# A change to a kernel

A Trainium2 kernel in raw Bass. Each change is traced through the code before it is run; then its result is given, and at the end why.

## The inputs

From the reference program:

~~~python
kernel_name = 'mk_xattn_ffn_d2_seqx_r8_7a8386'
~~~

The reference program's inputs, by name, type and shape:

~~~text
x: float32 [8, 128, 128]
ctx_768: float32 [8, 128, 96]
L0_xattn_Wq: float32 [128, 512]
L0_xattn_Wk: float32 [96, 512]
L0_xattn_Wv: float32 [96, 512]
L0_xattn_Wo: float32 [512, 128]
L0_xattn_bo: float32 [128]
L0_ffn_Wg: float32 [128, 8]
L0_ffn_W1: float32 [8, 128, 256]
L0_ffn_W2: float32 [8, 128, 256]
L0_ffn_W3: float32 [8, 256, 128]
L1_xattn_Wq: float32 [128, 128]
L1_xattn_bq: float32 [128]
L1_xattn_Wk: float32 [96, 128]
L1_xattn_bk: float32 [128]
L1_xattn_Wv: float32 [96, 128]
L1_xattn_bv: float32 [128]
L1_xattn_Wo: float32 [128, 128]
L1_xattn_bo: float32 [128]
L1_ffn_k0: bool [256, 512]
L1_ffn_k1: bool [512, 512]
L1_ffn_k2: bool [512, 128]
L1_ffn_s0: float32 []
L1_ffn_s1: float32 []
L1_ffn_s2: float32 []
~~~

## The kernel

This version passes the check below. Parts that the changes do not touch are left out, as marked.

~~~python
from contextlib import ExitStack
import concourse.bass as bass
from concourse import mybir
F32 = mybir.dt.float32
F32R = mybir.dt.float32r
I32 = mybir.dt.int32
U32 = mybir.dt.uint32
U8 = mybir.dt.uint8
ALU = mybir.AluOpType
ACT = mybir.ActivationFunctionType
X = mybir.AxisListType.X
P = 128
NB = 8
NP = NB // 2
TG = 512
NT = NB * P // TG
C = 128
CK = 96
CK1 = CK + 1
H0, D0 = 8, 64
I0 = H0 * D0
NC0 = I0 // P
E = 8
HID = 256
NH = HID // P
H1, D1 = 16, 8
NG = 4
NS = 4
VW = 32
F1, F2 = 512, 512
EPS = 1e-5
RSQRT_SEED = 0x5F3759DF
def f32(ap):
    return ap.bitcast(F32)
def program(nc, a, out):
    with ExitStack() as ctx:
        def sb(name, shape, dt=F32):
            return ctx.enter_context(nc.sbuf_tensor(name, shape, dt))
        def sem(name):
            return ctx.enter_context(nc.semaphore(name))
        x_sb = sb("x_sb", [P, NB, C])
        ctx_sb = sb("ctx_sb", [P, NB, CK])
# ... lines 43 to 46 left out
        ctxT = sb("ctxT", [CK1, NB * P])
        ctxT_hi = sb("ctxT_hi", [CK1, NB * P], F32R)
        ctxT_lo = sb("ctxT_lo", [CK1, NB * P], F32R)
# ... lines 50 to 60 left out
        wq0, wk0, w12 = w_raw[:, 0, :], w_raw[0:CK, 1, :], w_raw
        wq0_hi = sb("wq0_hi", [C, I0], F32R)
        wq0_lo = sb("wq0_lo", [C, I0], F32R)
        wk0_hi = sb("wk0_hi", [CK1, I0], F32R)
        wk0_lo = sb("wk0_lo", [CK1, I0], F32R)
        wv0 = sb("wv0", [CK, I0])
        wo0 = sb("wo0", [P, NC0, C])
        bo0 = sb("bo0", [P, C])
        kT0 = sb("kT0", [P, NC0, NB * P])
        v0 = sb("v0", [P, NB, I0])
        qo = sb("qo", [P, 2, 2, 2 * I0])
        q_z = qo[:, 0].rearrange("p a (k n) -> p a k n", k=NC0)
        q0 = q_z[:, 0]
# ... lines 74 to 102 left out
        wv1 = sb("wv1", [CK1, C])
# ... lines 104 to 116 left out
        h_a = sb("h_a", [P, 2, NG, TG], F32R)
# ... lines 118 to 134 left out
        lgT = kT0[0:E, 3, :]
        v1 = v0[:, :, 0:C]
        v_a = qo[:, :, :, :].rearrange("p z a (b h d) -> p (z a b) h d", h=H1, d=VW)
        q_all = h_c[:, :, :, :].rearrange("p s k n -> p (s k n)").rearrange("p (g n) -> p g n", g=NG)
        top_w = probs[:, :, :, :].rearrange("p s h k -> p s (h k)")[:, :, 0:TG].rearrange("p s (g m) -> p s g m", g=NG)
        q_sh = h_a[:, 0, 0:2, :]
        p1T = probsT[:, :, :, :].rearrange("p a (r g) q -> p a r g q", r=2)
        h_b = k_st[:, :, :].rearrange("p (s g) (u n) -> p s (g u) n", s=2, u=2)
        D_ORDER = ([(0, 0, m) for m in range(4)] + [(1, 0, 0), (1, 0, 1), (1, 0, 2), (0, 1, 0), (0, 1, 1), (0, 1, 2),
# ... lines 144 to 147 left out
        ps = ctx.enter_context(nc.psum_tensor("ps", [P, 8, 512], F32))
        D_POOL = (0, 2, 8)
        D_BANK = (1, 0, 2, 3, 4, 5)
        ND = len(D_BANK)
        def lo_count(n):
            return sum((m in D_POOL) == (n in D_POOL) for m in range(n + 1))
        M0 = 6
        NK1 = 2 * NP
        LN_BANK = ((M0, 5), (4, M0 + 1), (3, M0 + 1), (0, M0 + 1))
        S_BANK, E_BANK, W_BANK = 0, 2, 4
        def q_bank(n):
            return n if n < NG else 5 + 2 * (n % 2)
        def t_bank(b):
            return 5 if b < NB - 1 else M0
        def o_cols(b):
            return (W_BANK, 0) if b < NB - 1 else (M0, P)
        ld_x, ld_ctx, ld_v0, ld_w0, ld_w1, ld_d = (sem(n) for n in ("ld_x", "ld_ctx", "ld_v0", "ld_w0", "ld_w1", "ld_d"))
        ld_up = [sem("ld_up0"), sem("ld_up1")]
        ld_down = [sem("ld_down0"), sem("ld_down1")]
        stored = sem("stored")
        const_ok, zeros_ok, split_w0, split_w1, masks = (sem(n) for n in (
            "const_ok", "zeros_ok", "split_w0", "split_w1", "masks"))
        pool_step = sem("pool_step")
        ctxT_ps, ctxT_f, ctxT_h, ctxT_ok = (sem(n) for n in ("ctxT_ps", "ctxT_f", "ctxT_h", "ctxT_ok"))
        k0_ps, k0_ok_a, k0_ok_v, v0_ps, v0_ok = (sem(n) for n in ("k0_ps", "k0_ok_a", "k0_ok_v", "v0_ps", "v0_ok"))
        ln_st, ln_mv, ln_nw, ln_seed, ln_rs, ln_nm, ln_xn, ln_ps, ln_hi, ln_lo = (sem(n) for n in (
            "ln_st", "ln_mv", "ln_nw", "ln_seed", "ln_rs", "ln_nm", "ln_xn", "ln_ps", "ln_hi", "ln_lo"))
        xb0, xb1 = sem("xb0"), sem("xb1")
        a_q_ps, a_qe, a_qo, a_s, a_max, a_exp, a_pt_ps, a_pt_v, a_pt_a, a_o, a_rs, a_norm, a_oT, a_wo, a_x = (
            sem("a_" + n) for n in ("q_ps", "qe", "qo", "s", "max", "exp", "pt_ps", "pt_v", "pt_a", "o", "rs", "norm",
                                    "oT", "wo", "x"))
# ... lines 179 to 189 left out
        A = a
        def stacked(ap):
            return ap[:, :].rearrange("c (h p d) -> c h p d", p=NS, d=D1)
        def repeated(ap):
            return ap[:, :].rearrange("c (h d) -> c h d", d=D1).unsqueeze(2).to_broadcast([ap.shape[0], H1, NS, D1])
        def row(ap, n):
            return ap.rearrange("(o c) -> o c", o=1).to_broadcast([n, ap.shape[0]])
        block = ctx.enter_context(nc.Block())
        @block.sync
        def _(sp):
            sp.dma_start(ctx_sb[:, :, :], A["ctx_768"].rearrange("b t c -> t b c")).then_inc(ld_ctx, 16)
            sp.dma_start(wv0[:, :], A["L0_xattn_Wv"]).then_inc(ld_v0, 16)
            sp.dma_start(x_sb[:, :, :], A["x"].rearrange("b t c -> t b c")).then_inc(ld_x, 16)
            for dst, src in ((wk0, A["L0_xattn_Wk"]), (wq0, A["L0_xattn_Wq"]),
                             (wo0[:, :, :], A["L0_xattn_Wo"].rearrange("(k p) c -> p k c", p=P)),
                             (bo0[:, :], row(A["L0_xattn_bo"], P)), (wg[:, :], A["L0_ffn_Wg"])):
                sp.dma_start(dst, src).then_inc(ld_w0, 16)
            for dst, src in ((wq1[:, :], A["L1_xattn_Wq"]), (wk1[0:CK, :], A["L1_xattn_Wk"]),
                             (wk1[CK:CK1, :], row(A["L1_xattn_bk"], 1)), (wv1[0:CK, :], A["L1_xattn_Wv"]),
                             (wv1[CK:CK1, :], row(A["L1_xattn_bv"], 1)), (bq1[:, :], row(A["L1_xattn_bq"], 2)),
                             (wo1[:, :], A["L1_xattn_Wo"]), (bo1[:, :], row(A["L1_xattn_bo"], P))):
                sp.dma_start(dst, src).then_inc(ld_w1, 16)
            for dst, src in ((k0_i[:, :, :], A["L1_ffn_k0"].rearrange("(k p) c -> p k c", p=P)),
                             (k1_i[:, :, :], A["L1_ffn_k1"].rearrange("(k p) c -> p k c", p=P)),
                             (k2_i[:, :, :], A["L1_ffn_k2"].rearrange("(k p) c -> p k c", p=P)),
                             (scale[:, 0:1], row(A["L1_ffn_s0"], P)), (scale[:, 1:2], row(A["L1_ffn_s1"], P)),
                             (scale[:, 2:3], row(A["L1_ffn_s2"], P))):
                sp.dma_start(dst, src).then_inc(ld_d, 16)
            def load_up(e, buf):
                sp.dma_start(w12[:, buf, 0:HID], A["L0_ffn_W1"][bass.ds(e, 1)].rearrange("o p h -> p (o h)")).then_inc(ld_up[buf], 16)
                sp.dma_start(w12[:, buf, HID:2 * HID], A["L0_ffn_W2"][bass.ds(e, 1)].rearrange("o p h -> p (o h)")).then_inc(ld_up[buf], 16)
            def load_down(e, buf):
                sp.dma_start(w3[:, buf, :, :], A["L0_ffn_W3"][bass.ds(e, 1)].rearrange("o (k p) c -> p (o k) c", p=P)).then_inc(ld_down[buf], 16)
            sp.wait_ge(split_w0, 2)
            for buf in range(2):
                load_up(buf, buf)
                load_down(buf, buf)
            with sp.Fori(1, E // 2) as i:
                for buf in range(2):
                    sp.wait_ge(b_lo, i * 2 + (buf - 1))
                    load_up(i * 2 + buf, buf)
                    sp.wait_ge(b_y, i * 4 + (2 * buf - 2))
                    load_down(i * 2 + buf, buf)
            for t in range(NT):
                sp.wait_ge(d_x, t + 1)
                sp.dma_start(out[t * 4:t * 4 + 4].rearrange("b t c -> t b c"),
                             fin[:, t, :].rearrange("p (b c) -> p b c", c=C)).then_inc(stored, 16)
            sp.wait_ge(stored, 16 * NT)
        @block.gpsimd
        def _(pool):
            step = [0]
            def chain(ins):
                step[0] += 1
                ins.then_inc(pool_step, 1)
                pool.wait_ge(pool_step, step[0])
            def ln_root(s, t):
                pool.wait_ge(ln_seed, s)
                bs = slice(4 * t, 4 * t + 4)
                v, y, h, z = ve[:, bs], rs[:, bs], nt[:, bs], nu[:, bs]
                chain(pool.tensor_tensor(h, y, y, ALU.mult))
                chain(pool.tensor_tensor(h, h, v, ALU.mult))
                chain(pool.tensor_scalar(z, h, -10.0 / 3, None, ALU.add))
                chain(pool.tensor_tensor(z, z, h, ALU.mult))
                chain(pool.tensor_scalar(z, z, 5.0, None, ALU.add))
                chain(pool.tensor_tensor(y, z, y, ALU.mult))
                chain(pool.tensor_tensor(h, y, y, ALU.mult))
                chain(pool.tensor_tensor(h, h, v, ALU.mult))
                chain(pool.tensor_scalar(h, h, -0.5 * 0.375 ** 3, 1.5 * 0.375, ALU.mult, ALU.add))
                pool.tensor_tensor(y, h, y, ALU.mult).then_inc(ln_rs, 1)
            def ln_scale(s, t):
                pool.wait_ge(ln_rs, s)
                for b in range(4 * t, 4 * t + 4):
                    pool.tensor_scalar(xn[:, b, :], x_sb[:, b, :], meanvar[:, b, 0:1], rs[:, b:b + 1],
                                       ALU.subtract, ALU.mult).then_inc(ln_xn, 1)
            pool.memset(f32(ones[:, :]), 1.0).then_inc(const_ok, 1)
            chain(pool.memset(ident[:, :], 0.0))
            chain(pool.memset(zero[:, :], 0.0))
            pool.affine_select(out=ident[:, :], in_=ident[:, :], compare_op=ALU.not_equal, fill=1.0, base=0,
                               pattern=[[-1, P]], channel_multiplier=1).then_inc(const_ok, 1)
            pool.wait_ge(const_ok, 2)
            pool.memset(ctxT[CK:CK1, :], 1.0).then_inc(const_ok, 1)
            pool.wait_ge(const_ok, 3)
            chain(pool.iota(iota_e[:, :, :], [[0, NB], [1, E]], base=0, channel_multiplier=0,
                            allow_small_or_imprecise_dtypes=True))
            pool.iota(row_i[:, :], [[0, 1]], base=0, channel_multiplier=1).then_inc(const_ok, 1)
            pool.wait_ge(ld_w0, 16 * 5)
            for w, hi, lo in ((wk0, wk0_hi, wk0_lo), (wq0, wq0_hi, wq0_lo)):
                rows = w.shape[0]
                chain(pool.tensor_copy(hi[0:rows, :], w))
                pool.tensor_tensor(lo[0:rows, :], w, f32(hi[0:rows, :]), ALU.subtract).then_inc(split_w0, 1)
            pool.wait_ge(ld_x, 16)
            for b in range(NB):
                pool.wait_ge(ln_xn, b + 1)
                pool.tensor_tensor(x_sb[:, b, :], x_sb[:, b, :], bo0[:, :], ALU.add).then_inc(xb0, 1)
            pool.wait_ge(ld_w1, 16 * 8)
            def split_repeated(w, hi, lo):
                chain(pool.tensor_copy(stacked(hi), repeated(w)))
                chain(pool.tensor_tensor(stacked(lo), repeated(w), stacked(f32(hi)), ALU.subtract))
                chain(pool.memset(stacked(f32(hi))[:, :, NS - 1, :], 0.0))
                pool.memset(stacked(f32(lo))[:, :, NS - 1, :], 0.0).then_inc(split_w1, 1)
            pool.wait_ge(k0_ps, NC0 * NT)
            split_repeated(wk1, wk1_hi, wk1_lo)
            pool.wait_ge(split_w1, 1)
# ... lines 293 to 295 left out
            def split_expert(e, buf):
# ... lines 297 to 301 left out
                pool.wait_ge(b_hi, e + 1)
                pool.tensor_tensor(w12_lo[:, buf, :], w12[:, buf, :], f32(w12_hi[:, buf, :]), ALU.subtract).then_inc(b_lo, 1)
            split_expert(0, 0)
            split_expert(1, 1)
            pool.wait_ge(ld_d, 16 * 6)
            pool.tensor_scalar(d1_w[:, :, :], k1_u[:, :, :], 2.0, -1.0, ALU.mult, ALU.add).then_inc(d_w, 1)
            pool.tensor_scalar(d2_w[:, :, :], k2_u[:, :, :], 2.0, -1.0, ALU.mult, ALU.add).then_inc(d_w, 1)
            pool.wait_ge(a_q_ps, 2 * NP)
            split_repeated(wq1, wq1_hi, wq1_lo)
            ln_root(1, 0)
# ... lines 312 to 317 left out
            chain(pool.memset(v_a[:, :, :, D1:D1 + 1], 1.0))
            pool.wait_ge(v1_ok, NT)
            pool.tensor_copy(v_a[:, :, :, 0:D1], v1.rearrange("p b (h d) -> p b h d", d=D1)).then_inc(c_v, 1)
            for b in range(NB):
                if b == 4:
                    ln_root(2, 1)
                    pool.wait_ge(ln_rs, 2)
                    chain(pool.tensor_tensor(nm[:, 4:NB], meanvar[:, 4:NB, 0], rs[:, 4:NB], ALU.mult))
                    pool.tensor_scalar(nm[:, 4:NB], nm[:, 4:NB], -1.0, None, ALU.mult).then_inc(ln_nm, 1)
                pool.wait_ge(ln_xn, 2 * NB + b + 1)
                pool.tensor_tensor(x_sb[:, b, :], x_sb[:, b, :], bo1[:, :], ALU.add).then_inc(xb1, 1)
            ln_root(3, 0)
            ln_scale(3, 0)
            for n in D_POOL:
# ... lines 332 to 334 left out
                h = h_at[layer, t]
                pool.tensor_tensor(h[:, 1, m, :], relu[:, n % ND, :], f32(h[:, 0, m, :]), ALU.subtract).then_inc(d_lo_p, 1)
        @block.tensor
        def _(pe):
            def keep_clock(n, bank):
                for _ in range(2 * n):
                    pe.matmul(ps[:, bank, 0:P], ones[:, 0:1].to_broadcast([P, P]), ones[:, :], start=True, stop=True)
            def split3(dst, w_hi, w_lo, x_hi, x_lo, start=True, stop=True):
                pe.matmul(dst, w_hi, x_hi, start=start, stop=False)
                pe.matmul(dst, w_hi, x_lo, start=False, stop=False)
                return pe.matmul(dst, w_lo, x_hi, start=False, stop=stop)
            def ln_transposes(s, t):
                for k in range(4):
                    pe.wait_ge(ln_xn, NB * s + 4 * t + k + 1)
                    ins = pe.transpose(ps[:, LN_BANK[s][t], k * P:(k + 1) * P], xn[:, 4 * t + k, :], ident[:, :])
                ins.then_inc(ln_ps, 1)
            pe.wait_ge(const_ok, 1)
            keep_clock(8, 7)
            pe.wait_ge(const_ok, 2)
            pe.wait_ge(ld_ctx, 16)
            for b in range(NB):
                ins = pe.transpose(ps[0:CK, b // 4, (b % 4) * P:(b % 4 + 1) * P], ctx_sb[:, b, :], ident[:, :])
                if b % 4 == 3:
                    ins.then_inc(ctxT_ps, 1)
            pe.wait_ge(ld_v0, 16)
            for b in range(NB):
                pe.wait_ge(ctxT_f, b // 4 + 1)
                if b >= 2:
                    pe.wait_ge(v0_ok, b - 1)
                pe.matmul(ps[:, 4 + b % 2, :], ctxT[0:CK, b * P:(b + 1) * P], wv0[:, :],
                          start=True, stop=True).then_inc(v0_ps, 1)
            def k0_keys(t, k, bank):
                sl = slice(t * TG, (t + 1) * TG)
                split3(ps[:, bank, :], wk0_hi[0:CK, k * P:(k + 1) * P], wk0_lo[0:CK, k * P:(k + 1) * P],
                       ctxT_hi[0:CK, sl], ctxT_lo[0:CK, sl]).then_inc(k0_ps, 1)
            pe.wait_ge(split_w0, 1)
            pe.wait_ge(ctxT_ok, 1)
            for k in range(NC0):
                k0_keys(0, k, k)
                if k == 0:
                    ln_transposes(0, 0)
                if k == 2:
                    pe.wait_ge(v0_ok, NB)
                    ln_transposes(0, 1)
            pe.wait_ge(split_w0, 2)
            def a_queries(p):
                for m in range(2):
                    for k in (2 * m, 2 * m + 1):
                        ins = split3(ps[:, M0 + m, (k % 2) * 2 * P:(k % 2 + 1) * 2 * P],
                                     wq0_hi[:, k * P:(k + 1) * P], wq0_lo[:, k * P:(k + 1) * P],
                                     xT_hi[:, bass.ds(p * 2 * P, 2 * P)], xT_lo[:, bass.ds(p * 2 * P, 2 * P)])
                    ins.then_inc(a_q_ps, 1)
            def a_scores(p, j):
                for h in range(H0):
                    if j == 0 and h % 4 == 0:
                        pe.wait_ge(a_qe if h == 0 else a_qo, p + 1)
                    rows, k = slice(h % 2 * D0, (h % 2 + 1) * D0), h // 2
                    b = p * 2 + j
                    ins = pe.matmul(ps[:, 2 * j + h % 2, k * P:(k + 1) * P], q0[rows, k, j * P:(j + 1) * P],
                                    kT0[rows, k, b * P:(b + 1) * P], start=True, stop=True)
                ins.then_inc(a_s, 1)
            def a_probs_turn(p, j):
                pe.wait_ge(a_norm, p * 2 + j + 1)
                if j == 1:
                    pe.wait_ge(a_pt_a, p * 3 + 2)
                elif isinstance(p, int) and p == 0:
                    pe.wait_ge(k0_ok_v, 3)
                    pe.wait_ge(k0_ok_a, 3)
                for h in range(H0):
                    ins = pe.transpose(ps[:, 4 + h // 4, (h % 4) * P:(h % 4 + 1) * P], probs[:, j, h, :], ident[:, :])
                ins.then_inc(a_pt_ps, 1)
            def a_values(p, j):
                for h in range(H0):
                    if j == 1 and h == 0:
                        pe.wait_ge(a_pt_v, p + 1)
                    elif h % 4 == 0:
                        pe.wait_ge(a_pt_a, p * 3 + (2 * j + h // 4 + 1 - j))
                    rows = slice(h % 2 * D0, (h % 2 + 1) * D0)
                    ins = pe.matmul(ps[rows, M0 + j, (h // 2) * P:(h // 2 + 1) * P], v0[:, p * 2 + j, h * D0:(h + 1) * D0],
                                    probsT[:, j, h, :], start=True, stop=True)
                ins.then_inc(a_o, 1)
            def a_out(p, j, last):
                bank = (M0 if last else 4) + j
                pe.wait_ge(a_oT, p * 2 + j + 1)
                for k in range(NC0):
                    ins = pe.matmul(ps[:, bank, 0:C], oT[:, j, k * P:(k + 1) * P], wo0[:, k, :],
                                    start=(k == 0), stop=(k == NC0 - 1))
                ins.then_inc(a_wo, 1)
            def a_step(p, first, last):
                if not last:
                    if first:
                        pe.wait_ge(k0_ok_v, 5)
                    a_queries(p + 1)
                    if not first:
                        pe.wait_ge(a_x, p * 2)
                    a_probs_turn(p, 0)
                    a_scores(p + 1, 0)
                else:
                    pe.wait_ge(a_x, p * 2)
                    a_probs_turn(p, 0)
                    for t in range(NT):
                        for b in range(4):
                            bs = (4 * t + b) * P
                            ins = pe.matmul(ps[:, t, b * C:(b + 1) * C], ctxT[:, bs:bs + P], wv1[:, :],
                                            start=True, stop=True)
                        ins.then_inc(v1_ps, 1)
                a_probs_turn(p, 1)
                a_values(p, 0)
                if not last:
                    a_scores(p + 1, 1)
                a_values(p, 1)
                if last:
                    ln_transposes(1, 0)
                a_out(p, 0, last)
                a_out(p, 1, last)
            pe.wait_ge(ln_lo, 1)
            pe.wait_ge(ln_hi, 1)
            a_queries(0)
            pe.wait_ge(ctxT_ok, NT)
            k0_keys(1, 0, 4)
            pe.wait_ge(k0_ok_a, 2)
            pe.wait_ge(k0_ok_v, 2)
            a_scores(0, 0)
            pe.wait_ge(ln_lo, NT)
            pe.wait_ge(ln_hi, NT)
            k0_keys(1, 1, 5)
            a_scores(0, 1)
            k0_keys(1, 2, M0)
            k0_keys(1, 3, M0 + 1)
            a_step(0, True, False)
            for p in range(1, NP - 1):
                a_step(p, False, False)
            a_step(NP - 1, False, True)
# ... lines 468 to 474 left out
            def gate_logits(t):
                split3(ps[0:E, 5 - t, :], wg_hi[:, :], wg_lo[:, :],
                       xT_hi[:, t * TG:(t + 1) * TG], xT_lo[:, t * TG:(t + 1) * TG]).then_inc(g_T, 1)
            def b_hidden(q, buf, t, chunks=range(NH)):
                for c in chunks:
# ... lines 480 to 483 left out
                    for half, bank, s in ((0, c, b_h), (HID, 2 + c, b_g)):
                        w = slice(half + c * P, half + (c + 1) * P)
                        split3(ps[:, bank, :], w12_hi[:, buf, w], w12_lo[:, buf, w],
                               xT_hi[:, sl], xT_lo[:, sl]).then_inc(s, 1)
            def b_down(q, slot, buf, i):
                pe.wait_ge(ld_down[buf], i * 16 + 16)
# ... lines 490 to 704 left out
        def _(act):
            def table(function):
                act.activation(warm[:, :], zero[:, :], function)
            def ln_hi_copy(s, t):
                act.wait_ge(ln_ps, NT * s + t + 1)
                sl = slice(t * TG, (t + 1) * TG)
                act.activation(xT_hi[:, sl], ps[:, LN_BANK[s][t], :], ACT.Copy).then_inc(ln_hi, 1)
            for t in range(NT):
                act.wait_ge(ctxT_ps, t + 1)
                act.activation(ctxT[0:CK, t * TG:(t + 1) * TG], ps[0:CK, t, :], ACT.Copy).then_inc(ctxT_f, 1)
            act.wait_ge(const_ok, 3)
            act.wait_ge(ctxT_f, NT)
            for b in range(NB):
                act.wait_ge(v0_ps, b + 1)
                act.activation(v0[:, b, :], ps[:, 4 + b % 2, :], ACT.Copy).then_inc(v0_ok, 1)
                if b < NT:
                    sl = slice(b * TG, (b + 1) * TG)
                    act.activation(ctxT_hi[:, sl], ctxT[:, sl], ACT.Copy).then_inc(ctxT_h, 1)
            ln_hi_copy(0, 0)
            for k in (0, 2):
                act.wait_ge(k0_ps, k + 1)
                act.activation(kT0[:, k, 0:TG], ps[:, k, :], ACT.Copy).then_inc(k0_ok_a, 1)
            ln_hi_copy(0, 1)
            def a_query_copy(n):
                act.wait_ge(a_q_ps, n + 2)
                act.activation(q0[:, 2:4, :], ps[:, M0 + 1, :].rearrange("p (k t) -> p k t", k=2), ACT.Copy,
                               scale=D0 ** -0.5).then_inc(a_qo, 1)
            def a_exp_heads(p, j):
                act.wait_ge(a_max, p * 2 + j + 1)
                for h in range(H0):
                    ins = act.activation(probs[:, j, h, :], ps[:, 2 * j + h % 2, (h // 2) * P:(h // 2 + 1) * P], ACT.Exp,
                                         bias=negmax[:, j, h:h + 1], scale=1.0, accum_out=sums[:, j, h:h + 1])
                ins.then_inc(a_exp, 1)
            def a_oT_copy(p, j):
                act.wait_ge(a_o, p * 2 + j + 1)
                act.activation(oT[:, j, :], ps[:, M0 + j, :], ACT.Copy).then_inc(a_oT, 1)
            def a_probsT_copy(p, j):
                act.wait_ge(a_pt_ps, p * 2 + j + 1)
                for m in range(j, 2):
                    act.activation(probsT[:, j, 4 * m:4 * m + 4, :].rearrange("p h k -> p (h k)"), ps[:, 4 + m, :],
                                   ACT.Copy).then_inc(a_pt_a, 1)
            def a_step(p, last):
                if not last:
                    a_query_copy(p * 2 + 2)
                a_probsT_copy(p, 0)
                a_probsT_copy(p, 1)
                if not last:
                    a_exp_heads(p + 1, 0)
                a_oT_copy(p, 0)
                a_oT_copy(p, 1)
                if last:
                    for k in range(NT):
                        act.wait_ge(v1_ps, k + 1)
                        act.activation(v1[:, 4 * k:4 * k + 4, :], ps[:, k, :].rearrange("p (b c) -> p b c", c=C),
                                       ACT.Copy).then_inc(v1_ok, 1)
                    ln_hi_copy(1, 0)
                else:
                    a_exp_heads(p + 1, 1)
            a_query_copy(0)
            act.wait_ge(k0_ps, NC0 + 1)
            act.activation(kT0[:, 0, TG:2 * TG], ps[:, 4, :], ACT.Copy).then_inc(k0_ok_a, 1)
            a_exp_heads(0, 0)
            a_exp_heads(0, 1)
            with act.Fori(0, NP - 1) as p:
                a_step(p, False)
            a_step(NP - 1, True)
            table(ACT.Silu)
            def b_silu_step(q):
                for c in range(NH):
                    v = q * NH + c
                    act.wait_ge(b_h, v + 1)
                    if not (isinstance(q, int) and q == 0):
                        act.wait_ge(b_u, v - 1)
                    act.activation(silu[:, c, :], ps[:, c, :], ACT.Silu).then_inc(b_silu, 1)
            def k1_signed(i, m):
                act.wait_ge(k1_ps, i * 2 + (m + 1))
                act.activation(part[:, m, :], ps[:, M0 + m, :], ACT.Copy, scale=sign[:, 1:2]).then_inc(k1_part, 1)
            def gate_copy(t):
                act.wait_ge(g_T, t + 1)
                act.activation(lgT[:, t * TG:(t + 1) * TG], ps[0:E, 5 - t, :], ACT.Copy).then_inc(g_lT, 1)
            b_silu_step(0)
            ln_hi_copy(1, 1)
# ... lines 787 to 816 left out
            def c_exp_half(b, a):
                act.wait_ge(c_st, 2 * b + a + 1)
                act.activation(p1T[:, a, :, :, :].rearrange("p r g q -> p r (g q)"), ps[:, E_BANK:E_BANK + 2, :], ACT.Exp,
                               scale=D1 ** -0.5).then_inc(c_exp, 1)
# ... lines 821 to 877 left out
        def _(dve):
            nwt = [0]
            def ln_stats(b):
                dve.bn_stats(stats[:, b:b + 1, :].rearrange("p o s -> p (o s)") if isinstance(b, int) else
                             stats[:, bass.ds(b, 1), :].rearrange("p o s -> p (o s)"),
                             x_sb[:, b, :] if isinstance(b, int) else
                             x_sb[:, bass.ds(b, 1), :].rearrange("p o c -> p (o c)")).then_inc(ln_st, 1)
            def newton(ins):
                nwt[0] += 1
                ins.then_inc(ln_nw, 1)
                dve.wait_ge(ln_nw, nwt[0])
# ... lines 889 to 892 left out
            def ln_guess(s, t):
# ... lines 894 to 899 left out
                return ins
            def ln_seed_pool(s, t):
                ln_guess(s, t).then_inc(ln_seed, 1)
            def ln_root(s, t):
                bs = slice(4 * t, 4 * t + 4)
                newton(ln_guess(s, t))
                newton(dve.tensor_tensor(nt[:, bs], rs[:, bs], rs[:, bs], ALU.mult))
                newton(dve.tensor_tensor(nu[:, bs], nt[:, bs], ve[:, bs], ALU.mult))
                newton(dve.scalar_tensor_tensor(nt[:, bs], nu[:, bs], -10.0 / 3, nu[:, bs], ALU.add, ALU.mult))
                newton(dve.scalar_tensor_tensor(rs[:, bs], nt[:, bs], 5.0, rs[:, bs], ALU.add, ALU.mult))
                newton(dve.tensor_tensor(nt[:, bs], rs[:, bs], rs[:, bs], ALU.mult))
                newton(dve.scalar_tensor_tensor(nu[:, bs], nt[:, bs], -0.5 * 0.375 ** 3, ve[:, bs], ALU.mult, ALU.mult))
                newton(dve.scalar_tensor_tensor(rs[:, bs], nu[:, bs], 1.5 * 0.375, rs[:, bs], ALU.add, ALU.mult))
            def ln_scale(t):
                for b in range(4 * t, 4 * t + 4):
                    dve.tensor_scalar(xn[:, b, :], x_sb[:, b, :], meanvar[:, b, 0:1], rs[:, b:b + 1],
                                      ALU.subtract, ALU.mult).then_inc(ln_xn, 1)
            def ln_low(s, t):
                dve.wait_ge(ln_hi, NT * s + t + 1)
                sl = slice(t * TG, (t + 1) * TG)
                dve.tensor_tensor(xT_lo[:, sl], ps[:, LN_BANK[s][t], :], f32(xT_hi[:, sl]), ALU.subtract).then_inc(ln_lo, 1)
            dve.wait_ge(ld_x, 16)
            for b in range(NB):
                ln_stats(b)
            ln_root(0, 0)
            ln_scale(0)
            for t in range(NT):
                dve.wait_ge(ctxT_h, t + 1)
                sl = slice(t * TG, (t + 1) * TG)
                dve.tensor_tensor(ctxT_lo[:, sl], ctxT[:, sl], f32(ctxT_hi[:, sl]), ALU.subtract).then_inc(ctxT_ok, 1)
            ln_root(0, 1)
            ln_scale(1)
            def k0_copy(t, k, bank):
                dve.wait_ge(k0_ps, NC0 * t + k + 1)
                dve.tensor_copy(kT0[:, k, t * TG:(t + 1) * TG], ps[:, bank, :]).then_inc(k0_ok_v, 1)
            ln_low(0, 0)
            k0_copy(0, 1, 1)
            k0_copy(0, 3, 3)
            def small_weights():
                dve.wait_ge(ld_d, 16 * 6)
                dve.tensor_tensor(d0_w[:, :], k0_u[:, 0, :], k0_u[:, 1, :], ALU.subtract).then_inc(d_w, 1)
                dve.tensor_scalar(scale2[:, :], scale[:, :], 2.0, None, ALU.mult).then_inc(masks, 1)
                dve.wait_ge(masks, 1)
                dve.tensor_scalar(scale2[:, 0:1], scale2[:, 0:1], 2.0, None, ALU.mult).then_inc(masks, 1)
                dve.wait_ge(ld_w0, 16 * 5)
                dve.tensor_copy(wg_hi[:, :], wg[:, :]).then_inc(masks, 1)
                dve.wait_ge(masks, 3)
                dve.tensor_tensor(wg_lo[:, :], wg[:, :], f32(wg_hi[:, :]), ALU.subtract).then_inc(masks, 1)
            def stack_masks():
                dve.wait_ge(const_ok, 4)
                dve.tensor_scalar(bit_i[:, 0:1], row_i[:, :], 4, 1, ALU.logical_shift_right, ALU.bitwise_and).then_inc(masks, 1)
                dve.tensor_scalar(bit_i[:, 1:2], row_i[:, :], 3, 3, ALU.logical_shift_right, ALU.bitwise_and).then_inc(masks, 1)
# ... lines 952 to 958 left out
                dve.wait_ge(masks, 10)
                dve.wait_ge(ld_w1, 16 * 8)
                dve.tensor_scalar(bq1_r[:, :], bq1[:, :], sign[0:2, 2:3], None, ALU.mult).then_inc(masks, 1)
                dve.wait_ge(masks, 11)
# ... lines 963 to 966 left out
            def a_query_copy(n):
                dve.wait_ge(a_q_ps, n + 1)
                dve.tensor_scalar(q0[:, 0:2, :], ps[:, M0, :].rearrange("p (k t) -> p k t", k=2), D0 ** -0.5, None,
                                  ALU.mult).then_inc(a_qe, 1)
            def a_rowmax(p, j):
                dve.wait_ge(a_s, p * 2 + j + 1)
                dve.tensor_reduce(negmax[:, j, :].rearrange("p (h a) -> p a h", a=2),
                                  ps[:, 2 * j:2 * j + 2, :].rearrange("p a (h k) -> p a h k", k=P),
                                  X, ALU.max, negate=True).then_inc(a_max, 1)
            def a_probsT_copy(p):
                dve.wait_ge(a_pt_ps, p * 2 + 2)
                dve.tensor_copy(probsT[:, 1, 0:4, :].rearrange("p h k -> p (h k)"), ps[:, 4, :]).then_inc(a_pt_v, 1)
            def a_normalise(p, j):
                dve.wait_ge(a_exp, p * 2 + j + 1)
                dve.reciprocal(rsum[:, j, :], sums[:, j, :]).then_inc(a_rs, 1)
                dve.wait_ge(a_rs, p * 2 + j + 1)
                dve.tensor_tensor(probs[:, j, :, :], probs[:, j, :, :],
                                  rsum[:, j, :].unsqueeze(2).to_broadcast([P, H0, P]), ALU.mult).then_inc(a_norm, 1)
            def a_residual(p, j, last):
                dve.wait_ge(a_wo, p * 2 + j + 1)
                xs = x_sb[:, bass.ds(p * 2 + j, 1), :].rearrange("p o c -> p (o c)")
                dve.tensor_tensor(xs, ps[:, (M0 if last else 4) + j, 0:C], xs, ALU.add).then_inc(a_x, 1)
            def a_step(p, first, last):
                if not last:
                    a_query_copy(p * 2 + 2)
                if last:
                    ln_seed_pool(1, 0)
                a_normalise(p, 1)
                if not last:
                    a_rowmax(p + 1, 0)
                    a_probsT_copy(p)
                if not first:
                    for j in range(2):
                        dve.wait_ge(a_x, p * 2 + (j - 1))
                        ln_stats(p * 2 + (j - 2))
                if last:
                    a_probsT_copy(p)
                    dve.wait_ge(ln_rs, 1)
                    ln_scale(0)
                else:
                    a_rowmax(p + 1, 1)
                    a_normalise(p + 1, 0)
                a_residual(p, 0, last)
                if last:
                    ln_low(1, 0)
                a_residual(p, 1, last)
            a_query_copy(0)
            ln_low(0, 1)
            small_weights()
            a_rowmax(0, 0)
            k0_copy(1, 1, 5)
            a_rowmax(0, 1)
            k0_copy(1, 2, M0)
            k0_copy(1, 3, M0 + 1)
            a_normalise(0, 0)
            dve.wait_ge(xb0, NB)
            a_step(0, True, False)
            with dve.Fori(1, NP - 1) as p:
                a_step(p, False, False)
# ... lines 1026 to 1211 left out
_INS = ['x', 'ctx_768', 'L0_xattn_Wq', 'L0_xattn_Wk', 'L0_xattn_Wv', 'L0_xattn_Wo', 'L0_xattn_bo', 'L0_ffn_Wg',
# ... lines 1213 to 1215 left out
def kernel(**inputs):
# ... lines 1217 to 1222 left out
    for name in _INS:
# ... lines 1224 to 1228 left out
        args[name] = nc.dram_tensor(f"in_{name}", v.shape, _mybir.dt.from_np(v.dtype), kind="ExternalInput").ap()
    shape = inputs['x'].shape
    out = nc.dram_tensor("out_0", shape, _mybir.dt.float32, kind="ExternalOutput").ap()
# ... lines 1232 to 1235 left out
~~~

## The check

Each version is built for the chip and then run in the instruction-level simulator with its race detector on. The run must end, and the outputs must be finite and agree with the reference within bounds. A version can fail by a data race, a semaphore race, a deadlock, NaN or inf, wrong values, a read of memory that it has not written, or a refusal by the build. The simulator fills memory that was never written with NaN and refuses most reads of bytes that still belong to an earlier tile. The race detector takes semaphore waits and drains, with what follows from them, as order. Queue order serves between TensorE's matmuls and transposes, except in the row-tile case below; on another engine it does not order a compute instruction's write after an earlier compute instruction's read, whatever the distance. It also counts as data races, when nothing orders them, two engines on one PSUM bank and 32-partition quadrant, reads included; two matmuls from different row tiles of one tiling mode into one bank and quadrant; and two Pool instructions in which different Q7 cores both read or both write the same 16 partitions, the cores being counted from each operand's start partition. A wait on an engine's compute instruction covers its earlier compute instructions. Most reads of SBUF or PSUM bytes last written under another tensor's name are refused, padding included.

## Change 1, to the kernel above

~~~diff
--- before.py
+++ after.py
@@ -135,6 +135,7 @@
         lgT = kT0[0:E, 3, :]
         v1 = v0[:, :, 0:C]
         v_a = qo[:, :, :, :].rearrange("p z a (b h d) -> p (z a b) h d", h=H1, d=VW)
+        wv0_hi, wv0_lo = h_a[0:CK, 0, 2, :], h_a[0:CK, 0, 3, :]
         q_all = h_c[:, :, :, :].rearrange("p s k n -> p (s k n)").rearrange("p (g n) -> p g n", g=NG)
         top_w = probs[:, :, :, :].rearrange("p s h k -> p s (h k)")[:, :, 0:TG].rearrange("p s (g m) -> p s g m", g=NG)
         q_sh = h_a[:, 0, 0:2, :]
@@ -153,7 +154,7 @@
             return sum((m in D_POOL) == (n in D_POOL) for m in range(n + 1))
         M0 = 6
         NK1 = 2 * NP
-        LN_BANK = ((M0, 5), (4, M0 + 1), (3, M0 + 1), (0, M0 + 1))
+        LN_BANK = ((M0, M0), (4, M0 + 1), (3, M0 + 1), (0, M0 + 1))
         S_BANK, E_BANK, W_BANK = 0, 2, 4
         def q_bank(n):
             return n if n < NG else 5 + 2 * (n % 2)
@@ -161,7 +162,9 @@
             return 5 if b < NB - 1 else M0
         def o_cols(b):
             return (W_BANK, 0) if b < NB - 1 else (M0, P)
-        ld_x, ld_ctx, ld_v0, ld_w0, ld_w1, ld_d = (sem(n) for n in ("ld_x", "ld_ctx", "ld_v0", "ld_w0", "ld_w1", "ld_d"))
+        ld_k0, ld_v0, ld_q0, ld_w0, ld_w1, ld_d = (sem("ld_" + n) for n in ("k0", "v0", "q0", "w0", "w1", "d"))
+        ld_x = [sem("ld_x0"), sem("ld_x1")]
+        ld_ctx = [sem("ld_ctx0"), sem("ld_ctx1")]
         ld_up = [sem("ld_up0"), sem("ld_up1")]
         ld_down = [sem("ld_down0"), sem("ld_down1")]
         stored = sem("stored")
@@ -169,7 +172,8 @@
             "const_ok", "zeros_ok", "split_w0", "split_w1", "masks"))
         pool_step = sem("pool_step")
         ctxT_ps, ctxT_f, ctxT_h, ctxT_ok = (sem(n) for n in ("ctxT_ps", "ctxT_f", "ctxT_h", "ctxT_ok"))
-        k0_ps, k0_ok_a, k0_ok_v, v0_ps, v0_ok = (sem(n) for n in ("k0_ps", "k0_ok_a", "k0_ok_v", "v0_ps", "v0_ok"))
+        k0_ps, k0_ok_a, k0_ok_v, v0_ps, v0_ok_a, v0_ok_v = (
+            sem(n) for n in ("k0_ps", "k0_ok_a", "k0_ok_v", "v0_ps", "v0_ok_a", "v0_ok_v"))
         ln_st, ln_mv, ln_nw, ln_seed, ln_rs, ln_nm, ln_xn, ln_ps, ln_hi, ln_lo = (sem(n) for n in (
             "ln_st", "ln_mv", "ln_nw", "ln_seed", "ln_rs", "ln_nm", "ln_xn", "ln_ps", "ln_hi", "ln_lo"))
         xb0, xb1 = sem("xb0"), sem("xb1")
@@ -197,11 +201,16 @@
         block = ctx.enter_context(nc.Block())
         @block.sync
         def _(sp):
-            sp.dma_start(ctx_sb[:, :, :], A["ctx_768"].rearrange("b t c -> t b c")).then_inc(ld_ctx, 16)
+            def load_half(dst, src, t, done):
+                sp.dma_start(dst[:, 4 * t:4 * t + 4, :], src[4 * t:4 * t + 4].rearrange("b t c -> t b c")).then_inc(done[t], 16)
+            sp.dma_start(wk0, A["L0_xattn_Wk"]).then_inc(ld_k0, 16)
+            for t in range(NT):
+                load_half(ctx_sb, A["ctx_768"], t, ld_ctx)
             sp.dma_start(wv0[:, :], A["L0_xattn_Wv"]).then_inc(ld_v0, 16)
-            sp.dma_start(x_sb[:, :, :], A["x"].rearrange("b t c -> t b c")).then_inc(ld_x, 16)
-            for dst, src in ((wk0, A["L0_xattn_Wk"]), (wq0, A["L0_xattn_Wq"]),
-                             (wo0[:, :, :], A["L0_xattn_Wo"].rearrange("(k p) c -> p k c", p=P)),
+            load_half(x_sb, A["x"], 0, ld_x)
+            sp.dma_start(wq0, A["L0_xattn_Wq"]).then_inc(ld_q0, 16)
+            load_half(x_sb, A["x"], 1, ld_x)
+            for dst, src in ((wo0[:, :, :], A["L0_xattn_Wo"].rearrange("(k p) c -> p k c", p=P)),
                              (bo0[:, :], row(A["L0_xattn_bo"], P)), (wg[:, :], A["L0_ffn_Wg"])):
                 sp.dma_start(dst, src).then_inc(ld_w0, 16)
             for dst, src in ((wq1[:, :], A["L1_xattn_Wq"]), (wk1[0:CK, :], A["L1_xattn_Wk"]),
@@ -220,7 +229,7 @@
                 sp.dma_start(w12[:, buf, HID:2 * HID], A["L0_ffn_W2"][bass.ds(e, 1)].rearrange("o p h -> p (o h)")).then_inc(ld_up[buf], 16)
             def load_down(e, buf):
                 sp.dma_start(w3[:, buf, :, :], A["L0_ffn_W3"][bass.ds(e, 1)].rearrange("o (k p) c -> p (o k) c", p=P)).then_inc(ld_down[buf], 16)
-            sp.wait_ge(split_w0, 2)
+            sp.wait_ge(split_w0, 3)
             for buf in range(2):
                 load_up(buf, buf)
                 load_down(buf, buf)
@@ -243,7 +252,7 @@
                 ins.then_inc(pool_step, 1)
                 pool.wait_ge(pool_step, step[0])
             def ln_root(s, t):
-                pool.wait_ge(ln_seed, s)
+                pool.wait_ge(ln_seed, s + 1)
                 bs = slice(4 * t, 4 * t + 4)
                 v, y, h, z = ve[:, bs], rs[:, bs], nt[:, bs], nu[:, bs]
                 chain(pool.tensor_tensor(h, y, y, ALU.mult))
@@ -257,7 +266,7 @@
                 chain(pool.tensor_scalar(h, h, -0.5 * 0.375 ** 3, 1.5 * 0.375, ALU.mult, ALU.add))
                 pool.tensor_tensor(y, h, y, ALU.mult).then_inc(ln_rs, 1)
             def ln_scale(s, t):
-                pool.wait_ge(ln_rs, s)
+                pool.wait_ge(ln_rs, s + 1)
                 for b in range(4 * t, 4 * t + 4):
                     pool.tensor_scalar(xn[:, b, :], x_sb[:, b, :], meanvar[:, b, 0:1], rs[:, b:b + 1],
                                        ALU.subtract, ALU.mult).then_inc(ln_xn, 1)
@@ -267,17 +276,23 @@
             pool.affine_select(out=ident[:, :], in_=ident[:, :], compare_op=ALU.not_equal, fill=1.0, base=0,
                                pattern=[[-1, P]], channel_multiplier=1).then_inc(const_ok, 1)
             pool.wait_ge(const_ok, 2)
-            pool.memset(ctxT[CK:CK1, :], 1.0).then_inc(const_ok, 1)
-            pool.wait_ge(const_ok, 3)
             chain(pool.iota(iota_e[:, :, :], [[0, NB], [1, E]], base=0, channel_multiplier=0,
                             allow_small_or_imprecise_dtypes=True))
             pool.iota(row_i[:, :], [[0, 1]], base=0, channel_multiplier=1).then_inc(const_ok, 1)
-            pool.wait_ge(ld_w0, 16 * 5)
-            for w, hi, lo in ((wk0, wk0_hi, wk0_lo), (wq0, wq0_hi, wq0_lo)):
-                rows = w.shape[0]
-                chain(pool.tensor_copy(hi[0:rows, :], w))
-                pool.tensor_tensor(lo[0:rows, :], w, f32(hi[0:rows, :]), ALU.subtract).then_inc(split_w0, 1)
-            pool.wait_ge(ld_x, 16)
+            for loaded, w, hi, lo in ((ld_k0, wk0, wk0_hi[0:CK, :], wk0_lo[0:CK, :]), (ld_v0, wv0[:, :], wv0_hi, wv0_lo),
+                                      (ld_q0, wq0, wq0_hi[:, :], wq0_lo[:, :])):
+                pool.wait_ge(loaded, 16)
+                chain(pool.tensor_copy(hi, w))
+                pool.tensor_tensor(lo, w, f32(hi), ALU.subtract).then_inc(split_w0, 1)
+            pool.wait_ge(split_w0, 3)
+            chain(pool.memset(ctxT[CK:CK1, :], 1.0))
+            chain(pool.memset(f32(ctxT_hi[CK:CK1, :]), 1.0))
+            pool.memset(f32(ctxT_lo[CK:CK1, :]), 0.0).then_inc(const_ok, 1)
+            pool.wait_ge(const_ok, 4)
+            pool.wait_ge(ld_x[1], 16)
+            ln_root(0, 1)
+            ln_scale(0, 1)
+            pool.wait_ge(ld_w0, 16 * 3)
             for b in range(NB):
                 pool.wait_ge(ln_xn, b + 1)
                 pool.tensor_tensor(x_sb[:, b, :], x_sb[:, b, :], bo0[:, :], ALU.add).then_inc(xb0, 1)
@@ -321,7 +336,7 @@
             for b in range(NB):
                 if b == 4:
                     ln_root(2, 1)
-                    pool.wait_ge(ln_rs, 2)
+                    pool.wait_ge(ln_rs, 3)
                     chain(pool.tensor_tensor(nm[:, 4:NB], meanvar[:, 4:NB, 0], rs[:, 4:NB], ALU.mult))
                     pool.tensor_scalar(nm[:, 4:NB], nm[:, 4:NB], -1.0, None, ALU.mult).then_inc(ln_nm, 1)
                 pool.wait_ge(ln_xn, 2 * NB + b + 1)
@@ -351,32 +366,36 @@
             pe.wait_ge(const_ok, 1)
             keep_clock(8, 7)
             pe.wait_ge(const_ok, 2)
-            pe.wait_ge(ld_ctx, 16)
             for b in range(NB):
+                if b % 4 == 0:
+                    pe.wait_ge(ld_ctx[b // 4], 16)
                 ins = pe.transpose(ps[0:CK, b // 4, (b % 4) * P:(b % 4 + 1) * P], ctx_sb[:, b, :], ident[:, :])
                 if b % 4 == 3:
                     ins.then_inc(ctxT_ps, 1)
-            pe.wait_ge(ld_v0, 16)
-            for b in range(NB):
-                pe.wait_ge(ctxT_f, b // 4 + 1)
-                if b >= 2:
-                    pe.wait_ge(v0_ok, b - 1)
-                pe.matmul(ps[:, 4 + b % 2, :], ctxT[0:CK, b * P:(b + 1) * P], wv0[:, :],
-                          start=True, stop=True).then_inc(v0_ps, 1)
+            keep_clock(2, 7)
             def k0_keys(t, k, bank):
                 sl = slice(t * TG, (t + 1) * TG)
                 split3(ps[:, bank, :], wk0_hi[0:CK, k * P:(k + 1) * P], wk0_lo[0:CK, k * P:(k + 1) * P],
                        ctxT_hi[0:CK, sl], ctxT_lo[0:CK, sl]).then_inc(k0_ps, 1)
+            def v0_values(b):
+                sl = slice(b * P, (b + 1) * P)
+                if b >= 2:
+                    pe.wait_ge(v0_ok_a, b - 1)
+                split3(ps[:, 4 + b % 2, :], ctxT_hi[0:CK, sl], ctxT_lo[0:CK, sl], wv0_hi, wv0_lo).then_inc(v0_ps, 1)
             pe.wait_ge(split_w0, 1)
             pe.wait_ge(ctxT_ok, 1)
-            for k in range(NC0):
-                k0_keys(0, k, k)
-                if k == 0:
-                    ln_transposes(0, 0)
-                if k == 2:
-                    pe.wait_ge(v0_ok, NB)
-                    ln_transposes(0, 1)
+            k0_keys(0, 0, 2)
+            k0_keys(0, 1, 3)
+            pe.wait_ge(ctxT_ok, NT)
+            pe.wait_ge(ctxT_f, NT)
+            k0_keys(0, 2, 0)
+            k0_keys(0, 3, 1)
             pe.wait_ge(split_w0, 2)
+            for b in range(4):
+                v0_values(b)
+            ln_transposes(0, 0)
+            v0_values(4)
+            v0_values(5)
             def a_queries(p):
                 for m in range(2):
                     for k in (2 * m, 2 * m + 1):
@@ -398,7 +417,7 @@
                 if j == 1:
                     pe.wait_ge(a_pt_a, p * 3 + 2)
                 elif isinstance(p, int) and p == 0:
-                    pe.wait_ge(k0_ok_v, 3)
+                    pe.wait_ge(k0_ok_v, 5)
                     pe.wait_ge(k0_ok_a, 3)
                 for h in range(H0):
                     ins = pe.transpose(ps[:, 4 + h // 4, (h % 4) * P:(h % 4 + 1) * P], probs[:, j, h, :], ident[:, :])
@@ -423,7 +442,7 @@
             def a_step(p, first, last):
                 if not last:
                     if first:
-                        pe.wait_ge(k0_ok_v, 5)
+                        pe.wait_ge(k0_ok_v, 4)
                     a_queries(p + 1)
                     if not first:
                         pe.wait_ge(a_x, p * 2)
@@ -432,6 +451,7 @@
                 else:
                     pe.wait_ge(a_x, p * 2)
                     a_probs_turn(p, 0)
+                    pe.wait_ge(const_ok, 4)
                     for t in range(NT):
                         for b in range(4):
                             bs = (4 * t + b) * P
@@ -445,23 +465,31 @@
                 a_values(p, 1)
                 if last:
                     ln_transposes(1, 0)
+                if first:
+                    pe.wait_ge(a_oT, 1)
+                    ln_transposes(0, 1)
+                    pe.wait_ge(ld_w0, 16 * 3)
                 a_out(p, 0, last)
                 a_out(p, 1, last)
+            pe.wait_ge(split_w0, 3)
             pe.wait_ge(ln_lo, 1)
             pe.wait_ge(ln_hi, 1)
             a_queries(0)
-            pe.wait_ge(ctxT_ok, NT)
-            k0_keys(1, 0, 4)
+            v0_values(6)
             pe.wait_ge(k0_ok_a, 2)
             pe.wait_ge(k0_ok_v, 2)
             a_scores(0, 0)
+            a_scores(0, 1)
+            v0_values(7)
+            k0_keys(1, 0, M0)
+            k0_keys(1, 1, M0 + 1)
+            pe.wait_ge(v0_ok_a, NB - 1)
+            k0_keys(1, 2, 4)
+            pe.wait_ge(v0_ok_v, 1)
+            k0_keys(1, 3, 5)
+            a_step(0, True, False)
             pe.wait_ge(ln_lo, NT)
             pe.wait_ge(ln_hi, NT)
-            k0_keys(1, 1, 5)
-            a_scores(0, 1)
-            k0_keys(1, 2, M0)
-            k0_keys(1, 3, M0 + 1)
-            a_step(0, True, False)
             for p in range(1, NP - 1):
                 a_step(p, False, False)
             a_step(NP - 1, False, True)
@@ -711,20 +739,23 @@
                 act.activation(xT_hi[:, sl], ps[:, LN_BANK[s][t], :], ACT.Copy).then_inc(ln_hi, 1)
             for t in range(NT):
                 act.wait_ge(ctxT_ps, t + 1)
+                act.activation(ctxT_hi[0:CK, t * TG:(t + 1) * TG], ps[0:CK, t, :], ACT.Copy).then_inc(ctxT_h, 1)
+            for t in range(NT):
+                act.wait_ge(ctxT_ok, t + 1)
                 act.activation(ctxT[0:CK, t * TG:(t + 1) * TG], ps[0:CK, t, :], ACT.Copy).then_inc(ctxT_f, 1)
-            act.wait_ge(const_ok, 3)
-            act.wait_ge(ctxT_f, NT)
-            for b in range(NB):
+            def k0_copy(t, k, bank):
+                act.wait_ge(k0_ps, NC0 * t + k + 1)
+                act.activation(kT0[:, k, t * TG:(t + 1) * TG], ps[:, bank, :], ACT.Copy).then_inc(k0_ok_a, 1)
+            def v0_copy(b):
                 act.wait_ge(v0_ps, b + 1)
-                act.activation(v0[:, b, :], ps[:, 4 + b % 2, :], ACT.Copy).then_inc(v0_ok, 1)
-                if b < NT:
-                    sl = slice(b * TG, (b + 1) * TG)
-                    act.activation(ctxT_hi[:, sl], ctxT[:, sl], ACT.Copy).then_inc(ctxT_h, 1)
+                act.activation(v0[:, b, :], ps[:, 4 + b % 2, :], ACT.Copy).then_inc(v0_ok_a, 1)
+            k0_copy(0, 0, 2)
+            k0_copy(0, 2, 0)
+            for b in range(4):
+                v0_copy(b)
             ln_hi_copy(0, 0)
-            for k in (0, 2):
-                act.wait_ge(k0_ps, k + 1)
-                act.activation(kT0[:, k, 0:TG], ps[:, k, :], ACT.Copy).then_inc(k0_ok_a, 1)
-            ln_hi_copy(0, 1)
+            v0_copy(4)
+            v0_copy(5)
             def a_query_copy(n):
                 act.wait_ge(a_q_ps, n + 2)
                 act.activation(q0[:, 2:4, :], ps[:, M0 + 1, :].rearrange("p (k t) -> p k t", k=2), ACT.Copy,
@@ -743,7 +774,7 @@
                 for m in range(j, 2):
                     act.activation(probsT[:, j, 4 * m:4 * m + 4, :].rearrange("p h k -> p (h k)"), ps[:, 4 + m, :],
                                    ACT.Copy).then_inc(a_pt_a, 1)
-            def a_step(p, last):
+            def a_step(p, first, last):
                 if not last:
                     a_query_copy(p * 2 + 2)
                 a_probsT_copy(p, 0)
@@ -752,6 +783,8 @@
                     a_exp_heads(p + 1, 0)
                 a_oT_copy(p, 0)
                 a_oT_copy(p, 1)
+                if first:
+                    ln_hi_copy(0, 1)
                 if last:
                     for k in range(NT):
                         act.wait_ge(v1_ps, k + 1)
@@ -761,13 +794,14 @@
                 else:
                     a_exp_heads(p + 1, 1)
             a_query_copy(0)
-            act.wait_ge(k0_ps, NC0 + 1)
-            act.activation(kT0[:, 0, TG:2 * TG], ps[:, 4, :], ACT.Copy).then_inc(k0_ok_a, 1)
+            v0_copy(6)
             a_exp_heads(0, 0)
+            k0_copy(1, 2, 4)
             a_exp_heads(0, 1)
-            with act.Fori(0, NP - 1) as p:
-                a_step(p, False)
-            a_step(NP - 1, True)
+            a_step(0, True, False)
+            with act.Fori(1, NP - 1) as p:
+                a_step(p, False, False)
+            a_step(NP - 1, False, True)
             table(ACT.Silu)
             def b_silu_step(q):
                 for c in range(NH):
@@ -918,30 +952,31 @@
                 dve.wait_ge(ln_hi, NT * s + t + 1)
                 sl = slice(t * TG, (t + 1) * TG)
                 dve.tensor_tensor(xT_lo[:, sl], ps[:, LN_BANK[s][t], :], f32(xT_hi[:, sl]), ALU.subtract).then_inc(ln_lo, 1)
-            dve.wait_ge(ld_x, 16)
-            for b in range(NB):
+            for t in range(NT):
+                dve.wait_ge(ctxT_h, t + 1)
+                sl = slice(t * TG, (t + 1) * TG)
+                dve.tensor_tensor(ctxT_lo[0:CK, sl], ps[0:CK, t, :], f32(ctxT_hi[0:CK, sl]), ALU.subtract).then_inc(ctxT_ok, 1)
+            dve.wait_ge(ld_x[0], 16)
+            for b in range(4):
                 ln_stats(b)
             ln_root(0, 0)
             ln_scale(0)
-            for t in range(NT):
-                dve.wait_ge(ctxT_h, t + 1)
-                sl = slice(t * TG, (t + 1) * TG)
-                dve.tensor_tensor(ctxT_lo[:, sl], ctxT[:, sl], f32(ctxT_hi[:, sl]), ALU.subtract).then_inc(ctxT_ok, 1)
-            ln_root(0, 1)
-            ln_scale(1)
             def k0_copy(t, k, bank):
                 dve.wait_ge(k0_ps, NC0 * t + k + 1)
                 dve.tensor_copy(kT0[:, k, t * TG:(t + 1) * TG], ps[:, bank, :]).then_inc(k0_ok_v, 1)
+            k0_copy(0, 1, 3)
+            dve.wait_ge(ld_x[1], 16)
+            for b in range(4, NB):
+                ln_stats(b)
             ln_low(0, 0)
-            k0_copy(0, 1, 1)
-            k0_copy(0, 3, 3)
+            k0_copy(0, 3, 1)
             def small_weights():
                 dve.wait_ge(ld_d, 16 * 6)
                 dve.tensor_tensor(d0_w[:, :], k0_u[:, 0, :], k0_u[:, 1, :], ALU.subtract).then_inc(d_w, 1)
                 dve.tensor_scalar(scale2[:, :], scale[:, :], 2.0, None, ALU.mult).then_inc(masks, 1)
                 dve.wait_ge(masks, 1)
                 dve.tensor_scalar(scale2[:, 0:1], scale2[:, 0:1], 2.0, None, ALU.mult).then_inc(masks, 1)
-                dve.wait_ge(ld_w0, 16 * 5)
+                dve.wait_ge(ld_w0, 16 * 3)
                 dve.tensor_copy(wg_hi[:, :], wg[:, :]).then_inc(masks, 1)
                 dve.wait_ge(masks, 3)
                 dve.tensor_tensor(wg_lo[:, :], wg[:, :], f32(wg_hi[:, :]), ALU.subtract).then_inc(masks, 1)
@@ -991,6 +1026,7 @@
                     a_query_copy(p * 2 + 2)
                 if last:
                     ln_seed_pool(1, 0)
+                    small_weights()
                 a_normalise(p, 1)
                 if not last:
                     a_rowmax(p + 1, 0)
@@ -1001,25 +1037,28 @@
                         ln_stats(p * 2 + (j - 2))
                 if last:
                     a_probsT_copy(p)
-                    dve.wait_ge(ln_rs, 1)
+                    dve.wait_ge(ln_rs, 2)
                     ln_scale(0)
                 else:
                     a_rowmax(p + 1, 1)
                     a_normalise(p + 1, 0)
+                if first:
+                    ln_low(0, 1)
+                    dve.wait_ge(xb0, NB)
                 a_residual(p, 0, last)
                 if last:
                     ln_low(1, 0)
                 a_residual(p, 1, last)
             a_query_copy(0)
-            ln_low(0, 1)
-            small_weights()
+            ln_seed_pool(0, 1)
             a_rowmax(0, 0)
-            k0_copy(1, 1, 5)
             a_rowmax(0, 1)
-            k0_copy(1, 2, M0)
-            k0_copy(1, 3, M0 + 1)
+            dve.wait_ge(v0_ps, NB)
+            dve.tensor_copy(v0[:, NB - 1, :], ps[:, 5, :]).then_inc(v0_ok_v, 1)
+            k0_copy(1, 0, M0)
+            k0_copy(1, 1, M0 + 1)
+            k0_copy(1, 3, 5)
             a_normalise(0, 0)
-            dve.wait_ge(xb0, NB)
             a_step(0, True, False)
             with dve.Fori(1, NP - 1) as p:
                 a_step(p, False, False)
~~~

### Trace

1. The hunks in order:
   - `wv0_hi, wv0_lo` become views of `h_a`, slots 2 and 3.
   - `LN_BANK[0][1]` goes from 5 to 6.
   - The load semaphores are split, and `v0_ok` becomes `v0_ok_a` and `v0_ok_v`.
   - SP loads in halves, and `split_w0` now goes to 3.
   - Pool `ln_root`/`ln_scale` thresholds rise by one. Pool splits wk0, wv0 and wq0, writes row 96 of three ctxT buffers, and runs layer norm (0,1).
   - PE reorders k0 and v0, and moves `ln_transposes(0,1)` into the first `a_step`.
   - ACT makes `ctxT_hi` straight from PSUM, shares the copies and peels step 0.
   - DVE makes `ctxT_lo` from PSUM, seeds (0,1) for Pool, moves `small_weights` into the last step and copies `v0[:, 7]`.

2. New operands. `h_a` is `[P, 2, NG, TG]` F32R, so each view is [96, 512], the shape of `wv0`. `q_sh` takes slots 0:2. In `split3`, the stationary operand is [96, 128], the moving one [96, 512] and the output one bank. Could a later writer of an unseen `h_a` view meet the v0 reads? Pool's expert work stands behind `pool.wait_ge(k0_ps, NC0 * NT)`, and the eighth `k0_ps` follows `v0_values(7)` in PE order. The writes under `wv0_hi` and `wv0_lo` come from Pool, before `split_w0` 2, for which PE waits before it reads.

3. ctxT start. PE transposes into banks 0 and 1. ACT reads bank 0 (`ctxT_h` 1), then DVE reads it (`ctxT_ok` 1), then ACT reads it again after `act.wait_ge(ctxT_ok, t + 1)`. ACT's hi copy of bank 1 meets DVE on bank 0 only; DVE enters bank 1 after `ctxT_h` 2. PE's k0 keys go to banks 2 and 3 first. Banks 0 and 1 are rewritten only after `ctxT_ok` 2 and `ctxT_f` 2. Each DVE subtract has one PSUM input.

4. Row 96. Does anyone read it before it is written? k0 and v0 use `0:CK`. The v1 matmuls read 97 rows after `pe.wait_ge(const_ok, 4)`. `const_ok` counts ones 1, ident 2, `row_i` 3, row memsets 4. A DVE wait for 4 still covers `row_i`. The three memsets use core 0 on partitions 96 to 111, where full-height Pool work uses core 6. `pool.wait_ge(split_w0, 3)` stands before them, chains stand between them, and `pool.wait_ge(const_ok, 4)` after. ACT lost `const_ok` 3, but its later read of `zero` is ordered through `ctxT_ps`, since PE had waited for `const_ok` 2.

5. v0 banks 4 and 5. b=2 waits for `v0_ok_a` 1, b=5 for 4, b=6 for 5, b=7 for 6. ACT copies 0 to 5 and then, after the query copy, 6. DVE copies 7 from bank 5 after `v0_ps` 8; ACT's read of bank 5 for b=5 ended before PE wrote b=7. `k0_keys(1, 2, 4)` waits for `v0_ok_a` 7, and `k0_keys(1, 3, 5)` for `v0_ok_v` 1. All copies are thereby ordered before `a_values`.

6. k0 counts. `k0_ps` goes 1 to 4 in banks 2, 3, 0, 1 and 5 to 8 in banks 6, 7, 4, 5. ACT takes the 1st, 3rd and 7th, so `k0_ok_a` ends at 3. DVE takes the 2nd, 4th, 5th, 6th and 8th, so `k0_ok_v` ends at 5. `a_scores(0, 0)` waits for 2 and 2, freeing banks 0 to 3. Its waits for `a_qe` and `a_qo` 1 free banks 6 and 7 for the next keys. `a_step(0)` waits for `k0_ok_v` 4 before queries in 6 and 7, and for 5 and 3 before turning into 4 and 5. Scores use 64-row tiles: their even and odd heads have separate banks, and earlier 96-row writes there were drained by the copies waited for. No row-tile pair is left unordered.

7. Layer norm (0,1). DVE runs 4 stats for t=0, then 4 for t=1. Does the hidden threshold in `ln_guess` permit this? Its lines are left out. The passing code calls (1,0) when `ln_st` is 8 + 4 = 12, so a per-half threshold must hold there; for s=0, t=0 the same form gives 4. Had it been a fixed 8 for the first half, this would hang; that part stays unseen.
   Seeds come in order (0,1) 1, (1,0) 2, then (2,1) and (3,0), against Pool's `s + 1`. The visible root waits with a fixed count are 2 on DVE for (1,0) and 3 on Pool for (2,1). `ln_xn` gets DVE's four first, then Pool's four behind `ln_seed`, so no mixed increments. Pool's x load wait is `ld_x[1]`; the first half reaches it through DVE.

8. Bank 6 in the first step. `a_queries(1)` fills it and DVE empties it (`a_qe` 2). `a_values(0, 0)` fills it and ACT empties it (`a_oT` 1). Then `pe.wait_ge(a_oT, 1)` precedes `ln_transposes(0, 1)`. ACT reads after `ln_ps` 2 and DVE after `ln_hi` 2. PE waits for `ln_lo` and `ln_hi` 2 before `a_queries(2)`, which is the first use of xT columns 512 on. `a_queries(1)` needs only 256 to 511.

9. Is there a cycle? Pool's root needs `ln_seed` 1, issued by DVE after `a_query_copy(0)`, which needs `split_w0` 3, reached by Pool earlier. In step 0 ACT runs exp(1,0) and both oT copies before `ln_hi_copy(0, 1)`. DVE's `a_normalise(1, 0)` needs `a_exp` 3, which stands before that copy. PE's transposes need `ln_xn` 8 from Pool, which waits on nothing later. `a_out` follows, then `a_wo`, then the residual. exp(1,1) needs `a_max` 4, given by `a_rowmax(1, 1)` before `ln_low`. No cycle appears.

10. Residual and x. Pool adds `bo0` after `ld_w0` 48 and each `ln_xn`. DVE's stats of blocks 4 to 7 end before `ln_seed`. DVE waits for `xb0` 8 before the first residual. `wo0` is covered by PE's `ld_w0` 48. SP overwrites `w_raw` only after all three splits.

11. Middle and last trips. For p=1 and 2 the ACT loop body is unchanged, merely starting at 1. p=3 adds `small_weights`, whose `masks` 1 to 4 still come before `stack_masks`, whose call is not printed, with its later 10 and 11. Its readers run after attention, most of them in left-out lines. ACT's v1 write over DVE's `v0[:, 7]` is ordered through `v0_ok_v`, PE and `v1_ps`.

12. v0 is now a three-term split product, as k0 already is, with only the lo-by-lo term dropped, so values stay near. The riskiest new access is `ln_transposes(0, 1)` in bank 6, closed by `pe.wait_ge(a_oT, 1)` before it and `pe.wait_ge(ln_lo, NT)` after it. No fault follows from the printed lines. What remains is the hidden stats threshold and any hidden wait on a renumbered semaphore. The forecast is a pass.

Verdict before the run: it passes the check (chance of passing: 84 in 100).

### Result

The version failed with a data race.

~~~text
RaceCondition: Single-core race (core 0)
READ(wv1) without proper synchronization with prior op WRITE(wv1) that updates ld_w1 to 64, but this READ only waited on ld_w1 >= 0. The prior op is SDMA packets on HWDGE queue of SP (qSPDynamicHW) engines 0,1,2,3,4,5,6,7,8,9,10,11,12,13,14,15 (#13 on engine 0).
Prior Instruction I-65 :  SP DMACopy out=[dt.float32@wv1_set:[[128, 96], [1, 128]]] in=[dt.float32@in_L1_xattn_Wv_set:[[128, 96], [1, 128]]] queue=qSPDynamicHW mode=Copy oob_is_err=True cce_op=AluOpType.bypass single_packet=False ant_dge_precooked=True  update:S[ld_w1]+=16
Current Instruction I-772 :  PE Matmult wait:S[const_ok]>=4 out=[dt.float32@ps_set:[[4096, 128], [1, 128]]] in=[dt.float32@wv1_set:[[128, 97], [1, 128]], dt.float32@ctxT_set:[[1024, 97], [1, 128]]] start_tensor_calc=True stop_tensor_calc=True tile_size=(128, 128) tile_position=(0, 0) 
~~~

## Trying a fix

The message sets PE's v1 matmul I-772, 97 rows of `wv1`, against SP's load I-65 of its first 96 rows. That load is the fourth on `ld_w1` and takes it to 64; the matmul's order holds only `ld_w1 >= 0`. The fifth load fills row 96. Before change 1, `small_weights()` ran before `a_rowmax(0, 0)`, and its `dve.wait_ge(ld_d, 16 * 6)`, on later loads of SP's queue, probably gave PE the missing order through `a_max` and `a_norm`. The change moved the call to the last step, ahead only of `a_normalise(p, 1)`, while PE's v1 matmuls follow `a_probs_turn(p, 0)`. `const_ok` 4 covers only Pool's memsets. PE needs all eight `ld_w1` loads, 128, because, with all eight in flight together, smaller counts of their shared semaphore prove no particular load. A wait at the reader keeps the move. Printed reads of `wo0` and Pool's weight splits have their own waits.

~~~diff
--- before.py
+++ after.py
@@ -453,4 +453,5 @@
                     a_probs_turn(p, 0)
                     pe.wait_ge(const_ok, 4)
+                    pe.wait_ge(ld_w1, 16 * 8)
                     for t in range(NT):
                         for b in range(4):
~~~

A count of 128 on `ld_w1` means all eight loads have landed, both parts of `wv1` included, before the first v1 matmul. SP issues them before its `split_w0` wait, so the added wait closes no cycle, and nothing else raises the semaphore. The risk is a second fault later: a left-out reader that leaned on the old early `ld_d` wait or on a renumbered count. From the last step on, `a_norm` carries DVE's `ld_d` wait to PE, so a pass is likelier. Chance of passing: 82 in 100.

The patched version passed the check.

The run confirms that PE's wait closes the race, and the check found no second fault behind it; the patched version was not run on a chip. It cures the fault. The v1 matmuls now also wait for loads that they do not read, such as `wo1`. By the printed code, the same wait on DVE before `a_rowmax(0, 0)` would serve too, since `a_norm` carries it to PE; that was not run. Two slips: `const_ok` 4 also covers Pool's iotas and splits, and the moved call stands ahead of `ln_scale(0)` and both residuals too, not "only" of `a_normalise(p, 1)`.

## Why change 1 failed

The deciding rule, from the Trainium skill's DMA page: only the full completion count says that data has landed. The same page says that an engine's increment lands only after its earlier writes, so the `ld_d` wait, on loads queued later, was the likely protection before the change. On a chip nothing holds PE back either; stale weights are possible if the load is late, though it is queued early (not run).

The trace in hindsight. Step 4 looked at the right matmul, yet asked only who writes row 96 of `ctxT`. "The v1 matmuls read 97 rows after `pe.wait_ge(const_ok, 4)`" leaves the other operand without a writer or a wait. Step 11 went wrong beside it: for the moved `small_weights` it checked the `masks` counts and the readers of its outputs, and did not ask what its `ld_d` wait gave to PE.

A search for `ld_w1` would have shown the gap: the printed waits are on Pool and DVE, and in the last step none reaches PE before `v1_ps`. Pool's wait precedes `ln_root(1, 0)`, but DVE passes that on through `ln_scale(0)` to `ln_transposes(1, 0)`, which PE issues after these matmuls. Step 12's "No fault follows from the printed lines" is therefore false. The two remaining risks that it named, the hidden stats threshold and a hidden wait on a renumbered semaphore, did not show in the check of the patched version.

To carry over. When a block with a DMA wait moves later on one engine, list every load that the wait covered, those queued earlier included, and recheck each other engine's first read of those loads. Check both operands of a matmul whose waits change.
